# A change to a kernel

A Trainium2 kernel in raw Bass. Each change is traced through the code before it is run; then its result is given, and at the end why.

## The inputs

The reference program's inputs, by name, type and shape:

~~~text
x: float32 [8, 512, 256]
ctx_1024: float32 [8, 64, 256]
L0_ffn_gamma: float32 [256]
L0_ffn_beta: float32 [256]
L0_ffn_w_q: float32 [2048, 256]
L0_ffn_keys: float32 [8, 64, 2, 128]
L0_ffn_key_in: float32 [4096, 256]
L0_ffn_key_out: float32 [4096, 256]
L1_xattn_ln_media_w: float32 [256]
L1_xattn_ln_media_b: float32 [256]
L1_xattn_ln_lat_w: float32 [256]
L1_xattn_ln_lat_b: float32 [256]
L1_xattn_Wq: float32 [256, 512]
L1_xattn_Wk: float32 [256, 512]
L1_xattn_Wv: float32 [256, 512]
L1_xattn_Wout: float32 [512, 256]
L1_ffn_weight: float32 [256, 256]
~~~

## The kernel

This version passes the check below. Parts that the changes do not touch are left out, as marked.

~~~python
import concourse.bass as bass
from concourse import mybir
from contextlib import ExitStack
F32 = mybir.dt.float32
F32R = mybir.dt.float32r
BF16 = mybir.dt.bfloat16
U32 = mybir.dt.uint32
# ... lines 8 to 13 stand in the diff
class Signal:
    def __init__(self, sem, per, start=0):
        self.sem, self.per, self.start = sem, per, start
    def at(self, i, k):
        return i * self.per + (self.start + k)
class Chain:
    def __init__(self, eng, sem, base=0):
        self.eng, self.sem, self.base, self.n = eng, sem, base, 0
    def link(self, ins):
        ins.then_inc(self.sem, 1)
        self.n += 1
        return self.n
    def wait(self, k=None):
        self.eng.wait_ge(self.sem, self.base + (self.n if k is None else k))
    def wait_apart(self, passed):
        wait_apart(self.eng, self.sem, self.base + self.n, passed)
def three_pass(pe, out, w_hi, w_lo, x_hi, x_lo, start, stop):
    pe.matmul(out, w_lo, x_hi, start=start, stop=False)
    pe.matmul(out, w_hi, x_lo, start=False, stop=False)
    return pe.matmul(out, w_hi, x_hi, start=False, stop=stop)
# ... lines 34 to 36 left out
def attend_context(nc, x, ctx, x1_dram, xt_dram, cst):
    B, N, D = x.shape
    S = ctx.shape[1]
    T, C = N // P, D // P
    PAIRS = D // 32
    SLICE = cst["key_rows"].shape[1] // B
    ident, neghalf, bn_out = cst["ident"], cst["neghalf"], cst["bn"]
    own = ExitStack()
    with own:
        def sb(name, shape, dt=F32):
            return own.enter_context(nc.sbuf_tensor(name, shape, dt))
        def two(name, shape, dt=F32):
            return [sb(f"{name}{p}", shape, dt) for p in range(2)]
        def sig(name, per=0, start=0):
            return Signal(own.enter_context(nc.semaphore(name)), per, start)
        bank = [own.enter_context(nc.psum_tensor(f"a_bank{i}", [P, 512], F32)) for i in range(8)]
        trans, score, value, back_b = bank[0:2], bank[2:4], bank[4:6], bank[6:8]
        ctx_rows = sb("a_ctx_rows", [P, B * S // P, D])
# ... lines 55 to 61 left out
        xa, xr = sb("a_xa", [P, T, D]), sb("a_xr", [P, T, D])
        rows, rows1 = sb("a_rows", [P, T, D]), sb("a_rows1", [P, T, D])
        q_hi, q_lo = sb("a_q_hi", [P, C, N], F32R), sb("a_q_lo", [P, C, N], F32R)
# ... lines 65 to 69 left out
        mean_var, var_eps, rstd = two("a_mean_var", [P, T, 2]), two("a_var_eps", [P, T]), two("a_rstd", [P, T])
# ... lines 71 to 86 left out
        dve_own, pool_own = sig("a_dve_own"), sig("a_pool_own")
# ... lines 88 to 100 left out
        def _(sp):
            def load_a(b):
                sp.wait_ge(rows_done.sem, rows_done.at(b, 0))
                sp.dma_start(xa[:, :, :], at_batch(x, b)).then_inc(xa_in.sem, 16)
# ... lines 105 to 114 left out
            def step(b, p, front, ahead, back):
                sp.wait_ge(x1_done.sem, x1_done.at(b, 0))
                sp.dma_start(xr[:, :, :], at_batch(x, b)).then_inc(xr_in.sem, 16)
# ... lines 118 to 131 left out
        def _(pool):
# ... lines 133 to 151 left out
            def rsqrt(var, rs, b, which, chain):
                wait_apart(pool, var.sem, var.at(b, 1), passed.sem)
                chain.link(pool.tensor_scalar(var_eps[which][:, :], mean_var[which][:, :, 1], EPS, None, ALU.add))
                chain.wait()
                pool.tensor_tensor(rstd[which][:, :], var_eps[which][:, :], neghalf[:, 0:T], ALU.pow).then_inc(rs.sem, 1)
# ... lines 157 to 183 left out
            first = Chain(pool, pool_own.sem)
# ... lines 185 to 194 left out
            def step(b, p, front, ahead, back):
# ... lines 196 to 209 left out
        def _(pe):
# ... lines 211 to 217 left out
            def front(b, p):
# ... lines 219 to 227 left out
                for g in range(PAIRS):
                    c, pair = g // 4, g % 4
                    pe.wait_ge(silu_done.sem, silu_done.at(b, g + 1 - 2))
                    w_hi = keys_hi[p][:, c, 2 * pair:2 * pair + 2, :].rearrange("p a b -> p (a b)")
                    w_lo = keys_lo[p][:, c, 2 * pair:2 * pair + 2, :].rearrange("p a b -> p (a b)")
# ... lines 233 to 259 left out
            def step(b, p, has_front, ahead, has_back):
# ... lines 261 to 269 left out
        def _(act):
# ... lines 271 to 287 left out
            def step(b, p, has_front, ahead, has_back):
# ... lines 289 to 300 left out
        def _(dve):
            def moments(chain, src, which):
                for t in range(T):
                    last = dve.bn_stats(stats[:, t, :], src[:, t, :])
                chain.link(last)
                chain.wait_apart(passed.sem)
                for t in range(T):
                    last = dve.bn_aggr(mean_var[which][:, t, :], stats[:, t, :])
                return last
            def normalise(dst, src, which):
                for t in range(T):
                    last = dve.tensor_scalar(dst[:, t, :], src[:, t, :], mean_var[which][:, t, 0:1], rstd[which][:, t:t + 1],
                                             ALU.subtract, ALU.mult)
                return last
# ... lines 315 to 331 left out
            def step(b, p, has_front, ahead, has_back):
# ... lines 333 to 353 left out
            first = Chain(dve, dve_own.sem)
# ... lines 355 to 374 left out
def retrieve_experts(nc, xt_dram, x1_dram, w_q, keys, x2_dram, cst):
    H, K, _, KD = keys.shape
    E, D = cst["key_in"].shape
    N = x1_dram.shape[0]
    C, NV, R, T = D // P, E // P, 2 * P, 2
# ... lines 380 to 382 left out
    HALF = PICK_HALF
    ident, bn = cst["ident"], cst["bn"]
    own = ExitStack()
    with own:
        def sb(name, shape, dt=F32):
            return own.enter_context(nc.sbuf_tensor(name, shape, dt))
        def sig(name, per=0, start=0):
            return Signal(own.enter_context(nc.semaphore(name)), per, start)
# ... lines 391 to 428 left out
        s_tr, s_act, s_dve = sig("b_s_tr"), sig("b_s_act"), sig("b_s_dve")
# ... lines 430 to 433 left out
        topk_done, map_done, exp_done = sig("b_topk", 2), sig("b_map", 2, 1), sig("b_exp", 2)
# ... lines 435 to 438 left out
        rows_in, kept = sig("b_rows_in", 16), sig("b_kept", 32, 32)
        DVE_FIRST, DVE_TURN = 17, 30
        POOL_TILE = 7
        dve_own, pool_own = sig("b_dve_own"), sig("b_pool_own")
# ... lines 443 to 469 left out
        def _(pool):
# ... lines 471 to 501 left out
            def prepare(j):
                chain = Chain(pool, pool_own.sem, j * (2 * POOL_TILE))
                place_picks(j, 0, chain)
                if not isinstance(j, int):
                    split_low(j)
                place_picks(j, 1, chain)
                assert chain.n == 2 * POOL_TILE, chain.n
# ... lines 509 to 610 left out
        def _(act):
# ... lines 612 to 626 left out
            def normalise(j):
                act.wait_ge(raw_in.sem, raw_in.at(j, 16))
                act.wait_ge(sims_done.sem, sims_done.at(j, 0))
                for c in range(C):
                    last = act.activation(x_norm[:, c, :], x_raw[:, c, :], ACT.Identity,
                                          bias=bn[:, 1, c:c + 1], scale=bn[:, 0, c:c + 1])
                last.then_inc(xn_ready.sem, 1)
# ... lines 634 to 660 left out
        def _(dve):
# ... lines 662 to 664 left out
            for c in range(C):
                for v in range(0, NV, 4):
                    dve.wait_ge(s_act.sem, 6 + n + 1)
                    lo = key_lo[:, c, v:v + 4, :].rearrange("p a b -> p (a b)")
                    hi = key_hi[:, c, v:v + 4, :].rearrange("p a b -> p (a b)").bitcast(F32)
# ... lines 670 to 719 left out
            def take_picks(j, t, chain):
# ... lines 721 to 727 left out
                chain.wait()
# ... lines 729 to 733 left out
                chain.wait()
                chain.link(dve.tensor_copy(part[:, 1, :], rest[:, :]))
                chain.wait()
                chain.link(dve.tensor_tensor(rest2[:, :], rest[:, :], part[:, 1, :], ALU.subtract))
                chain.wait()
                chain.link(dve.tensor_copy(part[:, 2, :], rest2[:, :]))
            def one_hots(j, t, chain):
                for h in range(2):
                    dve.wait_ge(w_done.sem, w_done.at(j, 8 * t + 4 * h + 4 - 8))
                    cols = slice(HALF * h, HALF * h + HALF)
# ... lines 744 to 751 left out
                    chain.wait()
# ... lines 753 to 765 left out
            def add_rows(j, t):
# ... lines 767 to 769 left out
                dve.tensor_tensor(x_rows[:, t, :], x_rows[:, t, :], up_b[:, 0:D], ALU.add).then_inc(x2_done.sem, 1)
            def turn(i, more, chain):
# ... lines 772 to 777 left out
                chain.wait()
# ... lines 779 to 786 left out
                if more:
                    take_picks(i + 1, 0, chain)
                    chain.wait()
            first = Chain(dve, dve_own.sem)
# ... lines 791 to 794 left out
            first.wait()
            assert first.n == DVE_FIRST, first.n
            with dve.Fori(0, BLOCKS - 1) as i:
                chain = Chain(dve, dve_own.sem, i * DVE_TURN + DVE_FIRST)
                turn(i, True, chain)
                assert chain.n == DVE_TURN, chain.n
            turn(BLOCKS - 1, False, Chain(dve, dve_own.sem, (BLOCKS - 1) * DVE_TURN + DVE_FIRST))
def attend_latents(nc, ctx, x2_dram, wts, out_dram, cst):
    B, S, D = ctx.shape
    N = x2_dram.shape[0] // B
    INNER = wts["wq"].shape[1]
    H, C, T, CH = 8, D // P, N // P, INNER // P
    DH = INNER // H
    F = N + S
    SCALE = DH ** -0.5
    ident, neghalf = cst["ident"], cst["neghalf"]
    own = ExitStack()
    with own:
        def sb(name, shape, dt=F32):
            return own.enter_context(nc.sbuf_tensor(name, shape, dt))
        def sig(name, per=0, start=0):
            return Signal(own.enter_context(nc.semaphore(name)), per, start)
# ... lines 817 to 822 stand in the diff
        w_lo = {n: sb(f"c_{n}_lo", [P, C, INNER], F32R) for n in names}
        w_out = sb("c_w_out", [P, CH, D])
        ternary = sb("c_ternary", [P, C, D], F32R)
        affine = sb("c_affine", [P, 4, C])
        wscale = sb("c_wscale", [P, 3])
        ones = sb("c_ones", [P, P])
        ctx_k_hi = sb("c_ctx_k_hi", [P, CH, B * S], F32R)
        ctx_k_lo = sb("c_ctx_k_lo", [P, CH, B * S], F32R)
        ctx_v = sb("c_ctx_v", [S, B, INNER])
# ... lines 832 to 845 stand in the diff
        probs_t = [sb(f"c_probs_t{e}", [P, T + 1, N]) for e in range(2)]
        heads = sb("c_heads", [P, CH, N])
        r_hi = sb("c_r_hi", [P, C, N], F32R)
        r_lo = sb("c_r_lo", [P, C, N], F32R)
        x3 = sb("c_x3", [P, T, D])
        nmax = sb("c_nmax", [P, H * T])
# ... lines 852 to 854 left out
        mean_var = sb("c_mean_var", [P, 3, T, 2])
        var_eps = sb("c_var_eps", [P, 3, T])
        rstd = sb("c_rstd", [P, 3, T])
        ld_w = {n: sig(f"c_ld_{n}") for n in names}
        ld_misc, ld_ctx = sig("c_ld_misc"), sig("c_ld_ctx")
# ... lines 860 to 870 stand in the diff
        av_done, heads_done = sig("c_av", 4, 4), sig("c_heads", 4, 1)
        wout_done, x3_done = sig("c_wout", 2), sig("c_x3", 2, 2)
        ft_done, f_hi, f_lo = sig("c_ft", 2), sig("c_fhi", 2), sig("c_flo", 2, 2)
        ff_done, y_done, kept = sig("c_ff", 2), sig("c_y", 2, 4), sig("c_kept", 16, 16)
        SETUP_DVE, SETUP_ACT = 12 + CH, 7 + CH + B
        dve_own, pool_own = sig("c_dve_own"), sig("c_pool_own")
        block = own.enter_context(nc.Block())
# ... lines 878 to 884 stand in the diff
        pair_turns = {2 * c + 3: c for c in range(CH - 1)}
        def ev_wait(eng, j, n):
            turn, n = (-1, n + 5 * H) if n < 0 else (0, n)
            hh, fc = n // 5, n % 5
            if fc in SCALAR_CHUNKS:
                eng.wait_ge(ev_act.sem, ev_act.at(j, 3 * hh + fc + 24 * turn))
            else:
# ... lines 892 to 898 stand in the diff
            sp.dma_start(lin_rows, wts["lin"].rearrange("(t p) d -> p t d", p=P)).then_inc(ld_misc.sem, 16)
# ... lines 900 to 915 stand in the diff
                load_z(i + 1)
                store(i)
            rows_through(B - 1)
            store(B - 1)
            sp.wait_ge(kept.sem, kept.at(B, 0))
        @block.gpsimd
# ... lines 922 to 932 stand in the diff
                chain.link(pool.tensor_scalar(var_eps[:, which, :], mean_var[:, which, :, 1], EPS, None, ALU.add))
# ... lines 934 to 944 stand in the diff
                    rsqrt(chain, var_z, rs_z, j + 1, 1, 0)
                    rsqrt(chain, var_z, rs_z, j + 1, 2, 1)
                if more:
# ... lines 948 to 956 stand in the diff
            turn(B - 1, False, Chain(pool, pool_own.sem, (B - 1) * 3 + 2))
        @block.tensor
        def _(pe):
            n = [0]
            def setup_step(last):
                last.then_inc(s_pe.sem, 1)
                n[0] += 1
# ... lines 964 to 972 stand in the diff
            for c in range(C):
# ... lines 974 to 995 stand in the diff
                    pe.wait_ge(y_done.sem, y_done.at(j, 0 - 2))
                else:
                    pe.wait_ge(proj_act.sem, proj_act.at(j, c))
                for t in range(T):
                    last = pe.transpose(sum_b[1][:, t * P:(t + 1) * P], z1[:, t, c * P:(c + 1) * P], ident[:, :])
                last.then_inc(proj_done.sem, 1)
            def project(j, first, last_one):
                if first == 2:
                    pe.wait_ge(exp_done.sem, exp_done.at(j, 0))
                    pe.wait_ge(zlo_done.sem, zlo_done.at(j, 1))
                for u in range(first, last_one + 1):
                    if 6 <= u < 10:
                        pe.wait_ge(proj_act.sem, proj_act.at(j, u - 4 + 1))
                    elif u >= 10:
                        pe.wait_ge(proj_dve.sem, proj_dve.at(j, u - 10 + 1))
                    o = pool4[u % 4]
                    for d in range(C):
                        if u >= 6:
                            name, c = ("wq", u - 6) if u < 10 else ("wk", u - 10)
                            cols = slice(c * P, (c + 1) * P)
                            last = three_pass(pe, o, w_hi[name][:, d, cols], w_lo[name][:, d, cols],
                                              z_hi[:, d, :], z_lo[:, d, :], d == 0, d == C - 1)
                        else:
                            cols = slice((u - 2) * P, (u - 1) * P)
                            last = three_pass(pe, o, z_hi[:, d, cols], z_lo[:, d, cols],
                                              w_hi["wv"][:, d, :], w_lo["wv"][:, d, :], d == 0, d == C - 1)
                    last.then_inc(proj_done.sem, 1)
            def scores(j, hh, t):
                k = T * hh + t
                if k >= 2:
# ... lines 1026 to 1034 stand in the diff
                if fc == 0:
                    pe.wait_ge(norm_done.sem, norm_done.at(j, T * hh + T))
                ev_wait(pe, j, n - 2)
                if n < 2:
                    pe.wait_ge(f_lo.sem, f_lo.at(j, n + 1 - 2))
                w = P if fc < T else S
                if w < P:
                    pe.sem_inc(passed.sem, 1)
                for t in range(T):
                    last = pe.transpose(turn_b[n % 2][0:w, t * P:(t + 1) * P], probs[hh % 2][:, t, fc * P:fc * P + w], ident[:, :])
                last.then_inc(turned.sem, 1)
            def weigh_values(j, c):
                for n in (5 * (2 * c + 1) + 3, 5 * (2 * c + 1) + 4):
                    ev_wait(pe, j, n)
                pe.wait_ge(heads_done.sem, heads_done.at(j, c + 1 - 1))
                if c == 0:
                    pe.wait_ge(vctx_done.sem, vctx_done.at(j, 1))
                    pe.wait_ge(y_done.sem, y_done.at(j, 1 - 2))
                for fc in range(T + 1):
                    for e in range(2):
                        cols = slice((2 * c + e) * DH, (2 * c + e + 1) * DH)
                        v = v_rows[:, fc, cols] if fc < T else v_ctx[:, cols]
                        w = P if fc < T else S
                        last = pe.matmul(sum_b[0][DH * e:DH * e + DH, :], v, probs_t[e][0:w, fc, :],
                                         start=(fc == 0), stop=(fc == T))
                last.then_inc(av_done.sem, 1)
# ... lines 1061 to 1066 stand in the diff
                            scores(j, hh, t)
                        if t == 0 and more and hh == H:
                            turn_rows(j + 1, 1)
                        if t == 1 and hh in pair_turns:
# ... lines 1071 to 1074 left out
                    if more and hh == H - 1:
                        turn_rows(j + 1, 0)
                weigh_values(j, CH - 1)
            def out_product(j, more):
                pe.wait_ge(heads_done.sem, heads_done.at(j, CH))
                if more:
                    pe.wait_ge(proj_act.sem, proj_act.at(j + 1, C))
                else:
                    pe.wait_ge(y_done.sem, y_done.at(j, 0))
                for half in range(2):
                    for t in (2 * half, 2 * half + 1):
                        for c in range(CH):
                            last = pe.matmul(sum_b[half][:, (t % 2) * D:(t % 2 + 1) * D], heads[:, c, t * P:(t + 1) * P],
                                             w_out[:, c, :], start=(c == 0), stop=(c == CH - 1))
                    last.then_inc(wout_done.sem, 1)
            def ternary_rows(j):
                pe.wait_ge(r3_done.sem, r3_done.at(j, 1))
                for c in range(C):
                    ev_wait(pe, j, 5 * H - 2 + c)
                    for t in range(T):
                        last = pe.transpose(turn_b[c][:, t * P:(t + 1) * P], z0[:, t, c * P:(c + 1) * P], ident[:, :])
                    last.then_inc(ft_done.sem, 1)
            def ternary_product(j):
                pe.wait_ge(f_lo.sem, f_lo.at(j, 2))
                for half in range(2):
                    for t in (2 * half, 2 * half + 1):
                        for c in range(C):
                            o = sum_b[half][:, (t % 2) * D:(t % 2 + 1) * D]
# ... lines 1103 to 1110 stand in the diff
                project(i + 1, 2, 5)
                out_product(i, True)
                project(i + 1, 6, 11)
                ternary_rows(i)
# ... lines 1115 to 1121 left out
        def _(act):
            for n in names:
                act.wait_ge(ld_w[n].sem, 16)
                act.activation(w_hi[n][:, :, :], w_raw[n], ACT.Copy).then_inc(s_act.sem, 1)
# ... lines 1126 to 1145 stand in the diff
                    act.activation(zt[:, c, :], sum_b[1][:, :], ACT.Identity, bias=affine[:, LAT_B, c:c + 1],
                                   scale=affine[:, LAT_W, c:c + 1]).then_inc(proj_act.sem, 1)
                else:
                    act.wait_ge(proj_act.sem, proj_act.at(j, C))
                    act.activation(z_hi[:, :, :], zt[:, :, :], ACT.Copy).then_inc(zhi_done.sem, 1)
            def project(j, first, last_one):
                for u in range(first, last_one + 1):
                    act.wait_ge(proj_done.sem, proj_done.at(j, u + 1))
                    o = pool4[u % 4]
                    if u < 6:
                        last = act.activation(v_rows[:, u - 2, :], o, ACT.Copy)
                    elif u < 10:
# ... lines 1158 to 1164 stand in the diff
                act.wait_ge(turned.sem, turned.at(j, n + 1))
                if fc == 1:
                    act.wait_ge(av_done.sem, av_done.at(j, hh // 2))
                act.activation(probs_t[hh % 2][:, fc, :], turn_b[n % 2][:, :], ACT.Copy).then_inc(ev_act.sem, 1)
            def attend(j, more):
                def take_heads(c):
                    act.wait_ge(av_done.sem, av_done.at(j, c + 1))
                    act.activation(heads[:, c, :], sum_b[0][:, :], ACT.Copy).then_inc(heads_done.sem, 1)
                for hh in range(H + 1):
                    if more and hh == H:
                        take_rows(j + 1, 0)
                        take_rows(j + 1, 1)
                    for t in range(T):
                        if hh < H:
                            k = T * hh + t
# ... lines 1180 to 1186 stand in the diff
                        if hh > 0:
                            for fc in slots[t]:
                                if fc in SCALAR_CHUNKS:
                                    take_chunk(j, hh - 1, fc)
                        if t == 1 and more and hh == H:
                            take_rows(j + 1, C)
                take_heads(CH - 1)
            def split_rows(j):
# ... lines 1195 to 1202 stand in the diff
                project(i + 1, 2, 11)
                split_rows(i)
                project(i + 1, 12, 13)
# ... lines 1206 to 1208 left out
        def _(dve):
            def moments(chain, src, which):
                for t in range(T):
                    last = dve.bn_stats(stats[:, t, :], src[:, t, :])
                chain.link(last)
                chain.wait_apart(passed.sem)
                for t in range(T):
                    last = dve.bn_aggr(mean_var[:, which, t, :], stats[:, t, :])
                return last
            def normalise(dst, src, which):
                for t in range(T):
# ... lines 1220 to 1251 stand in the diff
                    moments(chain, xz, 0).then_inc(var_z.sem, 1)
                elif step == 1:
                    dve.wait_ge(rs_z.sem, rs_z.at(j, 1))
                    dve.wait_ge(var_z.sem, var_z.at(j, 1))
                    normalise(z0, xz, 0).then_inc(z0_done.sem, 1)
                    dve.wait_ge(z0_done.sem, z0_done.at(j, 1))
                    moments(chain, z0, 1).then_inc(var_z.sem, 1)
                else:
                    dve.wait_ge(rs_z.sem, rs_z.at(j, 2))
                    dve.wait_ge(var_z.sem, var_z.at(j, 2))
                    normalise(z1, z0, 1).then_inc(z1_done.sem, 1)
            def split_low(j):
                dve.wait_ge(zhi_done.sem, zhi_done.at(j, 1))
                dve.tensor_tensor(z_lo[:, :, :], zt[:, :, :], z_hi[:, :, :].bitcast(F32), ALU.subtract).then_inc(zlo_done.sem, 1)
            def project(j, first, last_one):
                for u in range(first, last_one + 1):
                    dve.wait_ge(proj_act.sem, proj_act.at(j, u + 1))
                    o = pool4[u % 4]
                    if u < 10:
                        for e in range(2):
                            on = slice(64 * e, 64 * e + 64)
# ... lines 1273 to 1279 stand in the diff
                dve.reciprocal(inv[:, k:k + 1], sums[:, k:k + 1]).then_inc(inv_done.sem, 1)
                dve.wait_ge(inv_done.sem, inv_done.at(j, k + 1))
                p = probs[k // T % 2][:, k % T, :]
                dve.tensor_scalar(p, p, inv[:, k:k + 1], None, ALU.mult).then_inc(norm_done.sem, 1)
            def take_chunk(j, hh, fc):
                n = 5 * hh + fc
                dve.wait_ge(turned.sem, turned.at(j, n + 1))
                if fc == 0:
                    dve.wait_ge(av_done.sem, av_done.at(j, hh // 2))
                w = P if fc < T else S
                dve.tensor_copy(probs_t[hh % 2][0:w, fc, :], turn_b[n % 2][0:w, :]).then_inc(ev_dve.sem, 1)
            def attend(j, more, chain):
                for hh in range(H + 1):
                    for t in range(T):
                        k = T * hh + t
                        if t == 0 and hh > 0:
# ... lines 1296 to 1302 stand in the diff
                        if t == 1 and more and hh in pair_turns:
                            prepare(j + 1, chain, pair_turns[hh])
                        if hh > 0:
# ... lines 1306 to 1310 left out
            def add_attention(j, chain, more):
                dve.wait_ge(xr_in.sem, xr_in.at(j, 16))
                dve.wait_ge(kept.sem, kept.at(j, 0))
                for half in range(2):
                    dve.wait_ge(wout_done.sem, wout_done.at(j, half + 1))
                    dve.tensor_tensor(x3[:, 2 * half:2 * half + 2, :], xr[:, 2 * half:2 * half + 2, :],
                                      sum_b[half][:, :].rearrange("p (t d) -> p t d", t=2), ALU.add).then_inc(x3_done.sem, 1)
                dve.wait_ge(x3_done.sem, x3_done.at(j, 2))
                moments(chain, x3, 2).then_inc(var_x.sem, 1)
# ... lines 1320 to 1323 left out
                normalise(z0, x3, 2).then_inc(r3_done.sem, 1)
            def split_rows(j):
                for c in range(C):
                    dve.wait_ge(f_hi.sem, f_hi.at(j, c + 1))
                    dve.tensor_tensor(r_lo[:, c, :], turn_b[c][:, :], r_hi[:, c, :].bitcast(F32), ALU.subtract).then_inc(f_lo.sem, 1)
            def finish(j):
                for half in range(2):
# ... lines 1331 to 1340 stand in the diff
                attend(i, True, chain)
                add_attention(i, chain, True)
                project(i + 1, 8, 11)
                split_rows(i)
                project(i + 1, 12, 13)
                finish(i)
                assert chain.n == 3, chain.n
            chain = Chain(dve, dve_own.sem, (B - 1) * 3 + 2)
# ... lines 1349 to 1352 left out
def build(nc, x, ctx, gamma, beta, w_q, keys, key_in, key_out, media_w, media_b, lat_w, lat_b, wq, wk, wv, wout, lin, out):
    B, N, D = x.shape
    with ExitStack() as whole:
        ident = whole.enter_context(nc.sbuf_tensor("ident", [P, P], F32))
        neghalf = whole.enter_context(nc.sbuf_tensor("neghalf", [P, 8], F32))
        bn = whole.enter_context(nc.sbuf_tensor("bn", [P, 2, D // P], F32))
# ... lines 1359 to 1362 left out
        with ExitStack() as tables:
            rows = (P, key_in.shape[0] // P, D)
            cst["key_rows"] = tables.enter_context(nc.sbuf_tensor("key_rows", rows, F32))
            cst["key_up"] = tables.enter_context(nc.sbuf_tensor("key_up", rows, F32))
# ... lines 1367 to 1405 left out
~~~

## The check

Each version is built for the chip and then run in the instruction-level simulator with its race detector on. The run must end, and the outputs must be finite and agree with the reference within bounds. A version can fail by a data race, a semaphore race, a deadlock, NaN or inf, wrong values, a read of memory that it has not written, or a refusal by the build. The simulator fills memory that was never written with NaN and refuses most reads of bytes that still belong to an earlier tile.

## Change 1, to the kernel above

~~~diff
--- before.py
+++ after.py
@@ -8,6 +8,7 @@
 ALU = mybir.AluOpType
 ACT = mybir.ActivationFunctionType
 AXX = mybir.AxisListType.X
+AXXY = mybir.AxisListType.XY
 P = 128
 EPS = 1e-5
 PICK_HALF = 32
@@ -817,6 +818,7 @@
         score_b = [own.enter_context(nc.psum_tensor(f"c_score{i}", [P, 1024], F32)) for i in range(2)]
         turn_b = [own.enter_context(nc.psum_tensor(f"c_turn{i}", [P, 512], F32)) for i in range(2)]
         sum_b = [own.enter_context(nc.psum_tensor(f"c_sum{i}", [P, 512], F32)) for i in range(2)]
+        score_v = [b[:, :].rearrange("p (a n) -> p a n", a=2)[:, :, 0:F // 2] for b in score_b]
         pool4 = [score_b[i // 2][:, 512 * (i % 2):512 * (i % 2) + 512] for i in range(4)]
         names = ("wq", "wk", "wv")
         w_hi = {n: sb(f"c_{n}_hi", [P, C, INNER], F32R) for n in names}
@@ -832,14 +834,14 @@
         xz = sb("c_xz", [P, T, D])
         xr = sb("c_xr", [P, T, D])
         z0 = sb("c_z0", [P, T, D])
-        z1 = sb("c_z1", [P, T, D])
+        z1 = xz
         zt = sb("c_zt", [P, C, N])
         z_hi = sb("c_z_hi", [P, C, N], F32R)
         z_lo = sb("c_z_lo", [P, C, N], F32R)
         q_hi = [sb(f"c_q_hi{e}", [P, CH, N], F32R) for e in range(2)]
         q_lo = [sb(f"c_q_lo{e}", [P, CH, N], F32R) for e in range(2)]
-        k_hi = sb("c_k_hi", [P, CH, N], F32R)
-        k_lo = sb("c_k_lo", [P, CH, N], F32R)
+        k_hi = sb("c_k_hi", [P, CH, F], F32R)
+        k_lo = sb("c_k_lo", [P, CH, F], F32R)
         v_rows = sb("c_v_rows", [P, T, INNER])
         v_ctx = sb("c_v_ctx", [S, INNER])
         probs = [sb(f"c_probs{e}", [P, T, F]) for e in range(2)]
@@ -860,11 +862,11 @@
         s_act, s_dve, s_pe, s_pool = sig("c_s_act"), sig("c_s_dve"), sig("c_s_pe"), sig("c_s_pool")
         passed = sig("c_passed")
         xz_in, xr_in = sig("c_xz_in", 16), sig("c_xr_in", 16)
-        var_z, rs_z, z0_done, z1_done = sig("c_var_z", 2), sig("c_rs_z", 2), sig("c_z0", 1, 1), sig("c_z1", 1)
+        var_z, rs_z, z0_done, z1_done = sig("c_var_z", 2), sig("c_rs_z", 2), sig("c_z0", 1), sig("c_z1", 1)
         var_x, rs_x, r3_done = sig("c_var_x", 1), sig("c_rs_x", 1), sig("c_r3", 1)
         zhi_done, zlo_done = sig("c_zhi", 1), sig("c_zlo", 1)
         proj_done, proj_act, proj_dve = sig("c_proj", 14), sig("c_proj_act", 14), sig("c_proj_dve", 8)
-        vctx_done = sig("c_vctx", 1)
+        vctx_done, kctx_done = sig("c_vctx", 1), sig("c_kctx", 2)
         score_done, max_done, exp_done = sig("c_score", 32), sig("c_max", 32), sig("c_exp", 32, 2)
         inv_done, norm_done = sig("c_inv", 32), sig("c_norm", 32)
         turned, ev_act, ev_dve = sig("c_turned", 40, 10), sig("c_ev_act", 24, 2), sig("c_ev_dve", 16, 2)
@@ -878,7 +880,10 @@
         w_raw = {"wq": probs[0][:, :, :].rearrange("p a b -> p (a b)")[:, 0:C * INNER].rearrange("p (c n) -> p c n", c=C),
                  "wk": probs[1][:, :, :].rearrange("p a b -> p (a b)")[:, 0:C * INNER].rearrange("p (c n) -> p c n", c=C),
                  "wv": probs_t[0][:, 0:2, :]}
-        ctx_rows, lin_rows, tern_rows, above = xr[:, :, :], x3[:, 0:2, :], z0[:, 0:2, :], z0[:, 2:4, :]
+        ctx_rows, lin_rows = xr[:, :, :], x3[:, 0:2, :]
+        tern_rows, above, ctx_norm = [heads[:, a:b, :].rearrange("p a b -> p (a b)").rearrange("p (t d) -> p t d", d=D)
+                                      for a, b in ((0, 1), (1, 2), (2, 4))]
+        ctx_zt = probs_t[1][:, 0:C, :]
         MEDIA_W, MEDIA_B, LAT_W, LAT_B = range(4)
         slots = [(), (0, 1), (2,), (3, 4)]
         SCALAR_CHUNKS = (1, 2, 3)
@@ -892,7 +897,12 @@
                 eng.wait_ge(ev_dve.sem, ev_dve.at(j, 2 * hh + fc // 4 + 1 + 16 * turn))
         @block.sync
         def _(sp):
+            def load_z(j):
+                if not isinstance(j, int):
+                    sp.wait_ge(proj_act.sem, proj_act.at(j, C - 14))
+                sp.dma_start(xz[:, :, :], x2_dram[bass.ds(j * N, N), :].rearrange("(t p) d -> p t d", p=P)).then_inc(xz_in.sem, 16)
             sp.dma_start(ctx_rows, ctx.rearrange("b s d -> (b s) d").rearrange("(t p) d -> p t d", p=P)).then_inc(ld_ctx.sem, 16)
+            load_z(0)
             for k, name in enumerate(("media_w", "media_b", "lat_w", "lat_b")):
                 sp.dma_start(affine[:, k, :], wts[name].rearrange("(c p) -> p c", p=P),
                              allow_slow_non_contiguous=True).then_inc(ld_misc.sem, 16)
@@ -900,16 +910,12 @@
             sp.dma_start(w_out[:, :, :], wts["wout"].rearrange("(c p) d -> p c d", p=P)).then_inc(ld_misc.sem, 16)
             for n in names:
                 sp.dma_start(w_raw[n], wts[n].rearrange("(c p) n -> p c n", p=P)).then_inc(ld_w[n].sem, 16)
-            def load_z(j):
-                sp.wait_ge(z0_done.sem, z0_done.at(j, 0))
-                sp.dma_start(xz[:, :, :], x2_dram[bass.ds(j * N, N), :].rearrange("(t p) d -> p t d", p=P)).then_inc(xz_in.sem, 16)
             def rows_through(j):
                 sp.wait_ge(x3_done.sem, x3_done.at(j, 0))
                 sp.dma_start(xr[:, :, :], x2_dram[bass.ds(j * N, N), :].rearrange("(t p) d -> p t d", p=P)).then_inc(xr_in.sem, 16)
             def store(j):
                 sp.wait_ge(y_done.sem, y_done.at(j, 2))
                 sp.dma_start(out_dram[bass.ds(j * N, N), :].rearrange("(t p) d -> p t d", p=P), x3[:, :, :]).then_inc(kept.sem, 16)
-            load_z(0)
             sp.wait_ge(s_dve.sem, SETUP_DVE)
             with sp.Fori(0, B - 1) as i:
                 rows_through(i)
@@ -922,11 +928,7 @@
         def _(pool):
             chain = Chain(pool, s_pool.sem)
             chain.link(pool.memset(ones[:, :], 1.0))
-            for e in range(2):
-                for q in (q_hi[e], q_lo[e]):
-                    chain.wait()
-                    chain.link(pool.memset(q[64 * (1 - e):64 * (1 - e) + 64, :, :].bitcast(U32), 0))
-            for s in (z0_done, exp_done, turned, ev_act, ev_dve, av_done, heads_done, x3_done, f_lo, y_done, kept):
+            for s in (exp_done, turned, ev_act, ev_dve, av_done, heads_done, x3_done, f_lo, y_done, kept):
                 pool.sem_inc(s.sem, s.start)
             def rsqrt(chain, var, rs, j, k, which):
                 wait_apart(pool, var.sem, var.at(j, k), passed.sem)
@@ -934,11 +936,21 @@
                 chain.wait()
                 pool.tensor_tensor(rstd[:, which, :], var_eps[:, which, :], neghalf[:, 0:T], ALU.pow).then_inc(rs.sem, 1)
             pool.wait_ge(s_dve.sem, 2)
-            chain.link(pool.tensor_scalar(var_eps[:, 0, :], mean_var[:, 0, :, 1], EPS, None, ALU.add))
+            chain.link(pool.tensor_scalar(var_eps[:, 2, :], mean_var[:, 2, :, 1], EPS, None, ALU.add))
             chain.wait()
-            chain.link(pool.tensor_tensor(rstd[:, 0, :], var_eps[:, 0, :], neghalf[:, 0:T], ALU.pow))
+            chain.link(pool.tensor_tensor(rstd[:, 2, :], var_eps[:, 2, :], neghalf[:, 0:T], ALU.pow))
+            first = Chain(pool, pool_own.sem)
+            rsqrt(first, var_z, rs_z, 0, 1, 0)
+            rsqrt(first, var_z, rs_z, 0, 2, 1)
+            pool.wait_ge(rs_z.sem, rs_z.at(0, 2))
+            for e in range(2):
+                for q in (q_hi[e], q_lo[e]):
+                    chain.wait()
+                    chain.link(pool.memset(q[64 * (1 - e):64 * (1 - e) + 64, :, :].bitcast(U32), 0))
             def values_of_context(j):
                 wait_apart(pool, av_done.sem, av_done.at(j, 0), passed.sem)
+                for dst, src in ((k_hi, ctx_k_hi), (k_lo, ctx_k_lo)):
+                    pool.tensor_copy(dst[:, :, N:F], src[:, :, bass.ds(j * S, S)]).then_inc(kctx_done.sem, 1)
                 pool.tensor_copy(v_ctx[:, :], ctx_v[:, bass.ds(j, 1), :].rearrange("p a n -> p (a n)")).then_inc(vctx_done.sem, 1)
             def turn(j, more, chain):
                 if more:
@@ -948,9 +960,6 @@
                     values_of_context(j + 1)
                 rsqrt(chain, var_x, rs_x, j, 1, 2)
             pool.wait_ge(s_act.sem, SETUP_ACT)
-            first = Chain(pool, pool_own.sem)
-            rsqrt(first, var_z, rs_z, 0, 1, 0)
-            rsqrt(first, var_z, rs_z, 0, 2, 1)
             values_of_context(0)
             with pool.Fori(0, B - 1) as i:
                 turn(i, True, Chain(pool, pool_own.sem, i * 3 + 2))
@@ -964,9 +973,9 @@
             pe.wait_ge(s_dve.sem, 3)
             for c in range(C):
                 for t in range(B * S // P):
-                    last = pe.transpose(turn_b[c][:, t * P:(t + 1) * P], z1[:, t, c * P:(c + 1) * P], ident[:, :])
+                    last = pe.transpose(turn_b[c][:, t * P:(t + 1) * P], ctx_norm[:, t, c * P:(c + 1) * P], ident[:, :])
                 setup_step(last)
-            pe.wait_ge(s_pool.sem, 5)
+            pe.wait_ge(s_pool.sem, 1)
             pe.wait_ge(s_dve.sem, 4)
             setup_step(pe.matmul(sum_b[0][:, 0:1], ones[:, :], wscale[:, 0:1], start=True, stop=True))
             pe.wait_ge(s_dve.sem, 8)
@@ -974,22 +983,6 @@
                 for t in range(D // P):
                     last = pe.transpose(sum_b[c][:, t * P:(t + 1) * P], tern_rows[:, t, c * P:(c + 1) * P], ident[:, :])
                 setup_step(last)
-            pe.wait_ge(s_dve.sem, 12)
-            for c in range(CH):
-                for d in range(C):
-                    last = three_pass(pe, pool4[c], w_hi["wk"][:, d, c * P:(c + 1) * P], w_lo["wk"][:, d, c * P:(c + 1) * P],
-                                      z_hi[:, d, :], z_lo[:, d, :], d == 0, d == C - 1)
-                setup_step(last)
-            for b in range(B):
-                if b < 4:
-                    pe.wait_ge(s_dve.sem, 12 + b + 1)
-                else:
-                    pe.wait_ge(s_act.sem, SETUP_ACT - B + b - 4 + 1)
-                for d in range(C):
-                    last = three_pass(pe, pool4[b % 4][0:S, :], z_hi[:, d, b * S:(b + 1) * S], z_lo[:, d, b * S:(b + 1) * S],
-                                      w_hi["wv"][:, d, :], w_lo["wv"][:, d, :], d == 0, d == C - 1)
-                setup_step(last)
-            pe.wait_ge(s_act.sem, SETUP_ACT)
             def turn_rows(j, c):
                 if c == 0:
                     pe.wait_ge(z1_done.sem, z1_done.at(j, 1))
@@ -1026,9 +1019,10 @@
                     pe.wait_ge(exp_done.sem, exp_done.at(j, k + 1 - 2))
                 c, e = hh // 2, hh % 2
                 cols = slice(t * P, (t + 1) * P)
-                for o, hi, lo in ((score_b[k % 2][:, 0:N], k_hi[:, c, :], k_lo[:, c, :]),
-                                  (score_b[k % 2][:, N:F], ctx_k_hi[:, c, bass.ds(j * S, S)], ctx_k_lo[:, c, bass.ds(j * S, S)])):
-                    last = three_pass(pe, o, q_hi[e][:, c, cols], q_lo[e][:, c, cols], hi, lo, True, True)
+                for half in range(2):
+                    keys = slice(half * F // 2, (half + 1) * F // 2)
+                    last = three_pass(pe, score_v[k % 2][:, half, :], q_hi[e][:, c, cols], q_lo[e][:, c, cols],
+                                      k_hi[:, c, keys], k_lo[:, c, keys], True, True)
                 last.then_inc(score_done.sem, 1)
             def turn_probs(j, hh, fc):
                 n = 5 * hh + fc
@@ -1061,6 +1055,7 @@
             def attend(j, more):
                 pe.wait_ge(proj_act.sem, proj_act.at(j, 14))
                 pe.wait_ge(proj_dve.sem, proj_dve.at(j, 8))
+                pe.wait_ge(kctx_done.sem, kctx_done.at(j, 2))
                 for hh in range(H + 1):
                     for t in range(T):
                         if hh < H:
@@ -1103,8 +1098,25 @@
                             pe.matmul(o, r_lo[:, c, t * P:(t + 1) * P], ternary[:, c, :], start=(c == 0), stop=False)
                             last = pe.matmul(o, r_hi[:, c, t * P:(t + 1) * P], ternary[:, c, :], start=False, stop=(c == C - 1))
                     last.then_inc(ff_done.sem, 1)
-            for c in range(C):
-                turn_rows(0, c)
+            pe.wait_ge(s_dve.sem, 12)
+            for c in range(CH):
+                for d in range(C):
+                    last = three_pass(pe, pool4[c], w_hi["wk"][:, d, c * P:(c + 1) * P], w_lo["wk"][:, d, c * P:(c + 1) * P],
+                                      r_hi[:, d, :], r_lo[:, d, :], d == 0, d == C - 1)
+                setup_step(last)
+            pe.wait_ge(s_act.sem, 7)
+            for b in range(B):
+                if b % 4 == 0:
+                    turn_rows(0, b // 4)
+                if b < 4:
+                    pe.wait_ge(s_dve.sem, 12 + b + 1)
+                else:
+                    pe.wait_ge(s_act.sem, SETUP_ACT - B + b - 4 + 1)
+                for d in range(C):
+                    last = three_pass(pe, pool4[b % 4][0:S, :], r_hi[:, d, b * S:(b + 1) * S], r_lo[:, d, b * S:(b + 1) * S],
+                                      w_hi["wv"][:, d, :], w_lo["wv"][:, d, :], d == 0, d == C - 1)
+                setup_step(last)
+            pe.wait_ge(s_act.sem, SETUP_ACT)
             project(0, 2, 13)
             with pe.Fori(0, B - 1) as i:
                 attend(i, True)
@@ -1126,20 +1138,17 @@
             act.wait_ge(ld_misc.sem, 96)
             act.wait_ge(s_pe.sem, 2)
             for c in range(C):
-                last = act.activation(zt[:, c, :], turn_b[c][:, :], ACT.Identity,
+                last = act.activation(ctx_zt[:, c, :], turn_b[c][:, :], ACT.Identity,
                                       bias=affine[:, MEDIA_B, c:c + 1], scale=affine[:, MEDIA_W, c:c + 1])
             last.then_inc(s_act.sem, 1)
             act.wait_ge(s_act.sem, 4)
-            act.activation(z_hi[:, :, :], zt[:, :, :], ACT.Copy).then_inc(s_act.sem, 1)
+            act.activation(r_hi[:, :, :], ctx_zt, ACT.Copy).then_inc(s_act.sem, 1)
             for c in range(C):
                 act.wait_ge(s_pe.sem, 4 + c)
                 act.activation(ternary[:, c, :], sum_b[c][:, 0:D], ACT.Copy, scale=-1.0).then_inc(s_act.sem, 1)
             for c in range(CH):
                 act.wait_ge(s_pe.sem, 6 + c)
                 act.activation(ctx_k_hi[:, c, :], pool4[c], ACT.Copy).then_inc(s_act.sem, 1)
-            for b in range(B):
-                act.wait_ge(s_pe.sem, 10 + b)
-                act.activation(ctx_v[:, b, :], pool4[b % 4][0:S, :], ACT.Copy).then_inc(s_act.sem, 1)
             def take_rows(j, c):
                 if c < C:
                     act.wait_ge(proj_done.sem, proj_done.at(j, c + 1))
@@ -1158,7 +1167,7 @@
                         act.activation(q_hi[0][0:64, u - 6, :], o[0:64, :], ACT.Copy, scale=SCALE)
                         last = act.activation(q_hi[1][64:128, u - 6, :], o[64:128, :], ACT.Copy, scale=SCALE)
                     else:
-                        last = act.activation(k_hi[:, u - 10, :], o, ACT.Copy)
+                        last = act.activation(k_hi[:, u - 10, 0:N], o, ACT.Copy)
                     last.then_inc(proj_act.sem, 1)
             def take_chunk(j, hh, fc):
                 n = 5 * hh + fc
@@ -1180,7 +1189,7 @@
                             if t == 0:
                                 act.wait_ge(turned.sem, turned.at(j, 5 * hh + 5 - 10))
                             act.wait_ge(max_done.sem, max_done.at(j, k + 1))
-                            act.activation(probs[hh % 2][:, t, :], score_b[k % 2][:, 0:F], ACT.Exp, bias=nmax[:, k:k + 1],
+                            act.activation(probs[hh % 2][:, t, :].rearrange("p (a n) -> p a n", a=2), score_v[k % 2], ACT.Exp, bias=nmax[:, k:k + 1],
                                            accum_out=sums[:, k:k + 1]).then_inc(exp_done.sem, 1)
                         if t == 1 and hh in pair_turns:
                             take_heads(pair_turns[hh])
@@ -1195,8 +1204,15 @@
                 for c in range(C):
                     act.wait_ge(ft_done.sem, ft_done.at(j, c + 1))
                     act.activation(r_hi[:, c, :], turn_b[c][:, :], ACT.Copy).then_inc(f_hi.sem, 1)
-            for c in range(C + 1):
-                take_rows(0, c)
+            for b in range(B):
+                if b == 0:
+                    take_rows(0, 0)
+                elif b == 4:
+                    take_rows(0, 1)
+                    take_rows(0, C)
+                act.wait_ge(s_pe.sem, 10 + b)
+                act.activation(ctx_v[:, b, :], pool4[b % 4][0:S, :], ACT.Copy).then_inc(s_act.sem, 1)
+            act.wait_ge(s_pool.sem, 7)
             project(0, 2, 13)
             with act.Fori(0, B - 1) as i:
                 attend(i, True)
@@ -1220,32 +1236,6 @@
                     last = dve.tensor_scalar(dst[:, t, :], src[:, t, :], mean_var[:, which, t, 0:1], rstd[:, which, t:t + 1],
                                              ALU.subtract, ALU.mult)
                 return last
-            chain = Chain(dve, s_dve.sem)
-            dve.wait_ge(ld_ctx.sem, 16)
-            chain.link(moments(chain, ctx_rows, 0))
-            dve.wait_ge(s_pool.sem, 7)
-            dve.wait_ge(s_dve.sem, 2)
-            chain.link(normalise(z1, ctx_rows, 0))
-            dve.wait_ge(ld_misc.sem, 96)
-            chain.link(dve.tensor_reduce(out=wscale[:, 0:1], in_=lin_rows.rearrange("p a b -> p (a b)"), op=ALU.add, axis=AXX,
-                                         apply_absolute_value=True))
-            dve.wait_ge(s_pe.sem, 3)
-            chain.link(dve.tensor_scalar(wscale[:, 1:2], sum_b[0][:, 0:1], 1.0 / (D * D), EPS, ALU.mult, ALU.max))
-            chain.wait()
-            chain.link(dve.tensor_scalar(wscale[:, 2:3], wscale[:, 1:2], -0.5, None, ALU.mult))
-            chain.wait()
-            chain.link(dve.tensor_scalar(above, lin_rows, -1.0, wscale[:, 2:3], ALU.mult, ALU.is_lt))
-            chain.wait()
-            chain.link(dve.scalar_tensor_tensor(tern_rows, lin_rows, wscale[:, 2:3], above, ALU.is_lt, ALU.subtract))
-            for k, n in enumerate(names):
-                dve.wait_ge(s_act.sem, k + 1)
-                chain.link(dve.tensor_tensor(w_lo[n][:, :, :], w_raw[n], w_hi[n][:, :, :].bitcast(F32), ALU.subtract))
-            dve.wait_ge(s_act.sem, 5)
-            chain.link(dve.tensor_tensor(z_lo[:, :, :], zt[:, :, :], z_hi[:, :, :].bitcast(F32), ALU.subtract))
-            for c in range(CH):
-                dve.wait_ge(s_act.sem, 7 + c + 1)
-                chain.link(dve.tensor_tensor(ctx_k_lo[:, c, :], pool4[c], ctx_k_hi[:, c, :].bitcast(F32), ALU.subtract))
-            assert chain.n == SETUP_DVE, chain.n
             def prepare(j, chain, step):
                 if step == 0:
                     dve.wait_ge(xz_in.sem, xz_in.at(j, 16))
@@ -1273,7 +1263,7 @@
                             last = dve.scalar_tensor_tensor(q_lo[e][on, u - 6, :], o[on, :], SCALE,
                                                             q_hi[e][on, u - 6, :].bitcast(F32), ALU.mult, ALU.subtract)
                     else:
-                        last = dve.tensor_tensor(k_lo[:, u - 10, :], o, k_hi[:, u - 10, :].bitcast(F32), ALU.subtract)
+                        last = dve.tensor_tensor(k_lo[:, u - 10, 0:N], o, k_hi[:, u - 10, 0:N].bitcast(F32), ALU.subtract)
                     last.then_inc(proj_dve.sem, 1)
             def invert(j, k):
                 dve.wait_ge(exp_done.sem, exp_done.at(j, k + 1))
@@ -1296,7 +1286,7 @@
                             invert(j, k - 1)
                         if hh < H:
                             dve.wait_ge(score_done.sem, score_done.at(j, k + 1))
-                            dve.tensor_reduce(out=nmax[:, k:k + 1], in_=score_b[k % 2][:, 0:F], op=ALU.max, axis=AXX,
+                            dve.tensor_reduce(out=nmax[:, k:k + 1], in_=score_v[k % 2], op=ALU.max, axis=AXXY,
                                               negate=True).then_inc(max_done.sem, 1)
                         if t > 0 and hh < H:
                             invert(j, k - 1)
@@ -1331,10 +1321,39 @@
                     dve.wait_ge(ff_done.sem, ff_done.at(j, half + 1))
                     x = x3[:, 2 * half:2 * half + 2, :].rearrange("p t d -> p (t d)")
                     dve.scalar_tensor_tensor(x, sum_b[half][:, :], wscale[:, 1:2], x, ALU.mult, ALU.add).then_inc(y_done.sem, 1)
+            chain = Chain(dve, s_dve.sem)
+            dve.wait_ge(ld_ctx.sem, 16)
+            chain.link(moments(chain, ctx_rows, 2))
             first = Chain(dve, dve_own.sem)
-            for step in range(3):
-                prepare(0, first, step)
+            chain.wait()
+            prepare(0, first, 0)
+            dve.wait_ge(s_pool.sem, 3)
+            dve.wait_ge(s_dve.sem, 2)
+            chain.link(normalise(ctx_norm, ctx_rows, 2))
+            prepare(0, first, 1)
+            dve.wait_ge(ld_misc.sem, 96)
+            chain.link(dve.tensor_reduce(out=wscale[:, 0:1], in_=lin_rows.rearrange("p a b -> p (a b)"), op=ALU.add, axis=AXX,
+                                         apply_absolute_value=True))
+            dve.wait_ge(s_pe.sem, 3)
+            chain.link(dve.tensor_scalar(wscale[:, 1:2], sum_b[0][:, 0:1], 1.0 / (D * D), EPS, ALU.mult, ALU.max))
+            chain.wait()
+            chain.link(dve.tensor_scalar(wscale[:, 2:3], wscale[:, 1:2], -0.5, None, ALU.mult))
+            chain.wait()
+            chain.link(dve.tensor_scalar(above, lin_rows, -1.0, wscale[:, 2:3], ALU.mult, ALU.is_lt))
+            chain.wait()
+            chain.link(dve.scalar_tensor_tensor(tern_rows, lin_rows, wscale[:, 2:3], above, ALU.is_lt, ALU.subtract))
+            prepare(0, first, 2)
+            for k, n in enumerate(names):
+                dve.wait_ge(s_act.sem, k + 1)
+                chain.link(dve.tensor_tensor(w_lo[n][:, :, :], w_raw[n], w_hi[n][:, :, :].bitcast(F32), ALU.subtract))
+            dve.wait_ge(s_act.sem, 5)
+            chain.link(dve.tensor_tensor(r_lo[:, :, :], ctx_zt, r_hi[:, :, :].bitcast(F32), ALU.subtract))
+            for c in range(CH):
+                dve.wait_ge(s_act.sem, 7 + c + 1)
+                chain.link(dve.tensor_tensor(ctx_k_lo[:, c, :], pool4[c], ctx_k_hi[:, c, :].bitcast(F32), ALU.subtract))
+            assert chain.n == SETUP_DVE, chain.n
             split_low(0)
+            dve.wait_ge(s_pool.sem, 7)
             project(0, 6, 13)
             with dve.Fori(0, B - 1) as i:
                 chain = Chain(dve, dve_own.sem, i * 3 + 2)
~~~

### Trace

1. Hunks in order.
   - `AXXY` is added.
   - `score_v` views each two-bank `score_b` as `[P, 2, F//2]`.
   - `z1 = xz`, and `k_hi`/`k_lo` grow from N to F columns.
   - `z0_done` loses its start of 1, and `kctx_done` (per 2) is new.
   - `tern_rows`, `above` and `ctx_norm` move into `heads`; `ctx_zt` is `probs_t[1][:, 0:C, :]`.
   - SP: `load_z(0)` goes early, and later loads wait on `proj_act`.
   - Pool: context statistics use slot 2, the batch-0 `rsqrt` calls come before the q memsets, and context keys are copied into `k_hi`/`k_lo`.
   - PE: the context products read `r_hi`/`r_lo` and interleave with `turn_rows(0, c)`; scores are two halves.
   - ACT: the context split goes to `r_hi`, and `take_rows(0, ...)` interleaves with `ctx_v`.
   - DVE: setup interleaves with `prepare(0, first, step)`, and the maximum runs over XY.

2. Sizes. `w_raw` and `pool4` give INNER = 512 and CH = 4. T = 4 and N = 512. The setup counts with `b < 4` and context rows filling `xr` fit B = 8, S = 64. D = 256 gives C = 2 and F = 576. A half is 288 columns. `half * F // 2` gives 0, 288, 576. Each half starts at column 0 or 512 of `score_b`, so each matmul stays in one 2 KiB bank, under the 512-column limit of the Trainium skill's PSUM page. Each `three_pass(..., True, True)` starts its own bank, so neither half clears the other's bits.

3. Do the readers see the same layout? The maximum reads `score_v[k % 2]` over both free axes into one column. The Exp reads `[P, 2, 288]` and writes `probs[...]` split as `p (a n)`, so key index 288 + n lands at column 288 + n, which `turn_probs` slices by `fc * P`. Columns 512..575 are context keys in both `k_hi` and `probs`. The order holds, and the unread gap 288..511 never enters the maximum or the sum.

4. Who writes `k_hi[:, :, N:F]` before the first score? Pool runs `pool.wait_ge(s_act.sem, SETUP_ACT)`, which is 19, then copies from `ctx_k_hi` and `ctx_k_lo`. The low part is a DVE product, and the pool wait names only ACT. Does 19 cover DVE count 16? The last `ctx_v` waits `s_pe` 17; PE reached b = 3 only after `s_dve` 12 + 4 = 16, which is `ctx_k_lo[:, 3]`. The chain is transitive. PE then waits `kctx_done.at(j, 2)`.

5. Overwriting for batch j + 1: `av_done.at(j + 1, 0)` is 4j + 8. The start 4 plus 4(j + 1) increments reaches this only when batch j's last `weigh_values` is done, and PE matmuls finish in program order, so all scores of j have read the context columns. Projection writes `[..., 0:N]` only, disjoint from the copy. Two increments per batch (2, 4, ..., 16) match per = 2.

6. `z1 = xz`. In step 1, DVE normalises `z0` from `xz` and waits `z0_done.at(j, 1)`, now j + 1, with one increment per batch; the pool pre-increment and the SP user left together. Step 2 writes `xz` after that wait, so the reads of `xz` are complete. The next DMA into `xz` waits `proj_act.at(j, C - 14)`: for j = 1 this is 2, for j = 2 it is 16, for j = 7 it is 86. These are the two `take_rows` of batch j - 1, each after its `proj_done`, so both transposes of `z1` have been read. Could that wait close a cycle? `load_z(2)` is issued at i = 1 after `x3_done.at(1, 0)` = 4, by when `attend(0)` has run `take_rows(1, ...)`. No cycle.

7. DVE setup counts. Context `moments` gives 1 and 2, and `chain.wait()` covers 2 before `prepare(0, first, 0)` rewrites `stats`. Step 1 waits `var_z.at(0, 1)` before its own `bn_stats`. Context normalise is 3, `wscale` reduce 4, then 5, 6, `above` 7, `tern_rows` 8, the `w_lo` three 9 to 11, `r_lo` 12, `ctx_k_lo` 13 to 16. `SETUP_DVE` = 12 + 4 agrees. `first` ends at 2, matching base `i * 3 + 2`.

8. Pool setup. The `ones` memset is 1, `var_eps` 2, `rstd` 3. DVE waits 3 for `rstd` slot 2. PE waits 1 for `ones`; does the missing wait between memset and `tensor_scalar` allow a wrong count of 1? The second increment cannot come before the memset's own on one queue, since per-core shares are taken in order and completion needs all eight cores; PE's wait is also reached only with `s_dve` 4, behind DVE's `s_pool` 3. The memsets then reach 7. ACT and DVE both wait 7 before writing `q_hi`/`q_lo`, and PE reads q after their `proj_*` counts.

9. Deadlock walk. Pool needs `s_dve` 2, then `var_z` 1, then `var_z` 2. DVE gives 2 and `var_z` 1, needs `s_pool` 3 and `rs_z` 1, then gives `var_z` 2. It then needs `s_pe` 3; PE needs `s_dve` 3, `s_pool` 1, `s_dve` 4. `prepare(0, first, 2)` needs `rs_z` 2, which pool supplies without waiting for anyone else. DVE 12 needs `s_act` 5; ACT 4 needs `s_pe` 2. All resolve.

10. PE against ACT in the b loop. PE b = 0 runs `turn_rows(0, 0)` after `s_act` 7, so ACT has left `sum_b[1]`; z1 comes through `z1_done`. ACT takes row chunk 0, then `ctx_v` at `s_pe` 10. At b = 4, PE needs `proj_act` 1, already given, and transposes chunk 1; ACT, past `s_pe` 13, takes it and writes `z_hi`. PE then waits `s_act` 19 - 8 + 1 = 12, `ctx_v[0]`, before reusing `pool4[0]`. At b = 7 it is 15, `ctx_v[3]`. For b = 0..3, `s_dve` 13..16 protects the same banks from both readers. No two engines share a bank unordered.

11. Aliases. `tern_rows` is `heads[:, 0]`, `above` is `heads[:, 1]`, `ctx_norm` is `heads[:, 2:4]`: 512, 512 and 1024 words, disjoint. ACT writes `heads` only after `av_done`, long after PE's `s_dve` 12 and its own transposes. `ctx_zt` lives in `probs_t[1]`, while `w_raw["wv"]` is in `probs_t[0]`; its last reader is DVE 12. `r_hi`/`r_lo` are rewritten in `split_rows(0)`, behind PE's context products. `z0` no longer holds ternary data, so early preparation cannot destroy it.

12. Legality and space. Pool copies touch SBUF only and keep F32R on both sides. Dropping `z1` frees 4 KiB per partition, and the two key buffers add 1 KiB each, so space shrinks. The body of `wait_apart` is left out; its calls keep the existing form.

13. Weighing. No fault was found. The riskiest new access is pool's read of `ctx_k_lo` behind an ACT-only count, closed by PE's `pe.wait_ge(s_dve.sem, 12 + b + 1)` at b = 3. Second is `xz` as `z1`, closed by `proj_act.at(j, C - 14)`. The forecast is a pass.

Verdict before the run: it passes the check (chance of passing: 86 in 100).

### Result

The version passed the check.

## Why change 1 passed

A near version failed with a data race:

~~~text
RaceCondition: Serialization hazard (Pool instruction with Q7 core 4 writing SBUF partitions 64-79 then Pool instruction with Q7 core 0 writing SBUF partitions 64-79): the earlier instruction is Pool instruction #387 and engine Pool is only synchronized with Pool instructions through #386 when the current instruction issues; two Q7 cores both reading, or both writing, the same 16 SBUF partitions at the same time can corrupt data and hang the Pool engine (seen on trn2 hardware). Make the Pool engine wait for the earlier instruction's completion before it issues the current one.
Earlier instruction:
[cut]
~~~

From that version to this one:

~~~diff
--- before.py
+++ after.py
@@ -943,4 +943,5 @@
             rsqrt(first, var_z, rs_z, 0, 1, 0)
             rsqrt(first, var_z, rs_z, 0, 2, 1)
+            pool.wait_ge(rs_z.sem, rs_z.at(0, 2))
             for e in range(2):
                 for q in (q_hi[e], q_lo[e]):
~~~

The easiest place to break was Pool's new order. The second `rsqrt` now stands directly before the q memsets. Its last instruction is the `pool.tensor_tensor` that writes `rstd[:, which, :]`, with `which` = 1. It covers all 128 partitions from start 0, so Q7 core 4 writes partitions 64-79. The first memset, at `e` = 0, writes `q[64:128]`. Cores are counted from the operand's start, so core 0 writes the same 64-79.

`chain.wait()` does not order that pair: it waits for `s_pool` 3, reached by the earlier context `rstd`, while this `tensor_tensor` increments only `rs_z`. The added `pool.wait_ge(rs_z.sem, rs_z.at(0, 2))` waits for `rs_z` 2, which is its completion.

Without that line the message reports exactly cores 4 and 0 on 64-79. Pool instruction #387 is likely this `tensor_tensor`. #386 is likely the `tensor_scalar` that `rsqrt`'s own `chain.wait()` covers. The message supplies the rule: two Q7 cores may not write the same 16 partitions at once. The GPSIMD page adds that consecutive Pool instructions are no barrier between cores.

Between memsets, `chain.wait()` does order the switch from start 64 to start 0, since each memset is linked on that chain.

On a chip. No chip run of this version is shown, and a pass in the simulator leaves that open.

The trace in hindsight. The pass was reached without the deciding line: step 8 counted the memsets to 7 but never quoted the `rs_z` wait or compared start partitions, and step 13 ranked other accesses as riskiest. Step 8 is false in "reached only with `s_dve` 4": the wait before `pe.wait_ge(s_pool.sem, 1)` is `s_dve` 3; 4 is awaited after it. Step 9 is false in "without waiting for anyone else": the second `rsqrt` waits for `var_z` 2 from DVE, which DVE has already issued by then, so the walk still resolves. The counts in steps 4, 5, 6, 7 and 10 recount correctly. Step 2 inferred B, S and D, and step 12 left `wait_apart` unread. The pass settles those orders for the simulator only.

To carry over. When a change moves Pool instructions next to each other, compare the start partitions of neighbours that touch the same partitions, and check that a wait or an explicit drain between them covers the earlier one, not only older instructions of another chain.
